# Layer-0 row summation: two row groups per trip, fp32 one-hot matmuls instead of three bf16 parts, and a lag of four groups

A Trainium2 kernel in raw Bass, reviewed for correctness before it was run.

## The reference

~~~python
import numpy as np
import jax
import jax.numpy as jnp
def _softmax(x, axis=-1):
    return jax.nn.softmax(x, axis=axis)
def _gelu(x):
    return jax.nn.gelu(x, approximate=True)
def _silu(x):
    return jax.nn.silu(x)
def _sigmoid(x):
    return jax.nn.sigmoid(x)
def _layernorm(x, axis=-1, eps=1e-05):
    m = jnp.mean(x, axis=axis, keepdims=True)
    v = jnp.var(x, axis=axis, keepdims=True)
    return (x - m) / jnp.sqrt(v + eps)
def _scatter_add(tgt, idx, src, axis=0):
    return tgt.at[idx].add(src)
def _segment_sum(src, seg, n):
    return jax.ops.segment_sum(src, seg, n)
kernel_name = 'mk_gnn_resnorm_d2_gnn_r8_fc3208'
def setup_inputs(seed: int=0):
    np.random.seed(seed)
    _w = jnp.asarray
    def _rec_inputs():
        import jax
        import jax.numpy as jnp
        _gk = jax.random.key(seed)
        x = -0.000202 + 1 * jax.random.normal(jax.random.fold_in(_gk, 1), (12500, 64), jnp.float32)
        src = jax.random.randint(jax.random.fold_in(_gk, 2), (400000,), 0, 12500, jnp.int32)
        dst = jnp.minimum((12500 * jax.random.uniform(jax.random.fold_in(_gk, 3), (400000,)) ** 2.0).astype(jnp.int32), 99999)
        _o = jnp.argsort(dst, stable=True)
        src = src[_o]
        dst = dst[_o]
        edge_weight = jax.random.uniform(jax.random.fold_in(_gk, 12), (400000,), jnp.float32, 0.0, 0.999999)
        edge_weight1 = 0.000452788 + 0.999756 * jax.random.normal(jax.random.fold_in(_gk, 13), (400000, 1), jnp.float32)
        return (x, src, dst, edge_weight, edge_weight1)
    x, src, dst, edge_weight, edge_weight1 = _rec_inputs()
    def _L0_gnn_setup():
        import jax, jax.numpy as jnp
        import numpy as np
        N_NODES = 12500
        N_EDGES = 200000
        D_IN = 64
        D_OUT = 64
        key = jax.random.key(seed)
        k1, k2, k3, k4 = jax.random.split(key, 4)
        x = jax.random.normal(k1, (N_NODES, D_IN), dtype=jnp.float32)
        edge_index = jax.random.randint(k2, (2, N_EDGES), 0, N_NODES, dtype=jnp.int64)
        edge_weight = jax.random.uniform(k3, (N_EDGES,), dtype=jnp.float32)
        W = jax.random.normal(k4, (D_OUT, D_IN), dtype=jnp.float32) * (1.0 / np.sqrt(D_IN))
        b = jnp.zeros((D_OUT,), dtype=jnp.float32)
        return {'x': x, 'edge_index': edge_index, 'edge_weight': edge_weight, 'W': W, 'b': b}
    _L0_gnn_all = _L0_gnn_setup()
    _L0_gnn_in = {k: v for k, v in _L0_gnn_all.items() if k in ('W', 'b')}
    del _L0_gnn_all
    def _L1_gnn_setup():
        import jax, jax.numpy as jnp
        import numpy as np
        N = 12500
        E = 200000
        ND = 64
        ED = 1
        HD = 128
        key = jax.random.key(seed)
        ks = jax.random.split(key, 12)
        x = jax.random.normal(ks[0], (N, ND), dtype=jnp.float32)
        edge_index = jax.random.randint(ks[1], (2, E), 0, N, dtype=jnp.int32)
        edge_attr = jax.random.normal(ks[2], (E, ED), dtype=jnp.float32)
        s1 = 1.0 / np.sqrt(2 * ND + ED)
        W1 = jax.random.uniform(ks[3], (HD, 2 * ND + ED), minval=-s1, maxval=s1, dtype=jnp.float32)
        b1 = jax.random.uniform(ks[4], (HD,), minval=-s1, maxval=s1, dtype=jnp.float32)
        s2 = 1.0 / np.sqrt(HD)
        W2 = jax.random.uniform(ks[5], (ND, HD), minval=-s2, maxval=s2, dtype=jnp.float32)
        b2 = jax.random.uniform(ks[6], (ND,), minval=-s2, maxval=s2, dtype=jnp.float32)
        sg = 1.0 / np.sqrt(ND)
        W_ih = jax.random.uniform(ks[7], (3 * ND, ND), minval=-sg, maxval=sg, dtype=jnp.float32)
        b_ih = jax.random.uniform(ks[8], (3 * ND,), minval=-sg, maxval=sg, dtype=jnp.float32)
        W_hh = jax.random.uniform(ks[9], (3 * ND, ND), minval=-sg, maxval=sg, dtype=jnp.float32)
        b_hh = jax.random.uniform(ks[10], (3 * ND,), minval=-sg, maxval=sg, dtype=jnp.float32)
        return {'x': x, 'edge_index': edge_index, 'edge_attr': edge_attr, 'W1': W1, 'b1': b1, 'W2': W2, 'b2': b2, 'W_ih': W_ih, 'b_ih': b_ih, 'W_hh': W_hh, 'b_hh': b_hh}
    _L1_gnn_all = _L1_gnn_setup()
    _L1_gnn_in = {k: v for k, v in _L1_gnn_all.items() if k in ('W1', 'b1', 'W2', 'b2', 'W_ih', 'b_ih', 'W_hh', 'b_hh')}
    del _L1_gnn_all
    return {'x': x, 'src': src, 'dst': dst, 'edge_weight': edge_weight, 'edge_weight1': edge_weight1, 'L0_gnn_W': _L0_gnn_in['W'], 'L0_gnn_b': _L0_gnn_in['b'], 'L1_gnn_W1': _L1_gnn_in['W1'], 'L1_gnn_b1': _L1_gnn_in['b1'], 'L1_gnn_W2': _L1_gnn_in['W2'], 'L1_gnn_b2': _L1_gnn_in['b2'], 'L1_gnn_W_ih': _L1_gnn_in['W_ih'], 'L1_gnn_b_ih': _L1_gnn_in['b_ih'], 'L1_gnn_W_hh': _L1_gnn_in['W_hh'], 'L1_gnn_b_hh': _L1_gnn_in['b_hh']}
def reference(x, src, dst, edge_weight, edge_weight1, L0_gnn_W, L0_gnn_b, L1_gnn_W1, L1_gnn_b1, L1_gnn_W2, L1_gnn_b2, L1_gnn_W_ih, L1_gnn_b_ih, L1_gnn_W_hh, L1_gnn_b_hh):
    import jax
    import jax.numpy as jnp
    def _L0_gnn_ref(x, edge_index, edge_weight, W, b):
        import jax, jax.numpy as jnp
        import numpy as np
        N_NODES = 12500
        N_EDGES = 200000
        D_IN = 64
        D_OUT = 64
        N = x.shape[0]
        loop = jnp.arange(N, dtype=edge_index.dtype)
        row = jnp.concatenate([edge_index[0], loop])
        col = jnp.concatenate([edge_index[1], loop])
        w = jnp.concatenate([edge_weight, jnp.ones((N,), dtype=x.dtype)])
        deg = jax.ops.segment_sum(w, row, num_segments=N)
        safe = jnp.where(deg > 0, deg, 1.0)
        dinv = jnp.where(deg > 0, safe ** (-0.5), 0.0)
        norm_w = dinv[row] * w * dinv[col]
        agg = jax.ops.segment_sum(norm_w[:, None] * x[col], row, num_segments=N)
        return agg @ W.T + b
    def _L1_gnn_ref(x, edge_index, edge_attr, W1, b1, W2, b2, W_ih, b_ih, W_hh, b_hh):
        import jax, jax.numpy as jnp
        import numpy as np
        N = 12500
        E = 200000
        ND = 64
        ED = 1
        HD = 128
        src, dst = (edge_index[0], edge_index[1])
        m = jnp.concatenate([x[src], x[dst], edge_attr], axis=-1)
        m = jax.nn.relu(m @ W1.T + b1) @ W2.T + b2
        aggr = jnp.zeros_like(x).at[dst].add(m)
        gi = aggr @ W_ih.T + b_ih
        gh = x @ W_hh.T + b_hh
        i_r, i_z, i_n = jnp.split(gi, 3, axis=-1)
        h_r, h_z, h_n = jnp.split(gh, 3, axis=-1)
        r = jax.nn.sigmoid(i_r + h_r)
        z = jax.nn.sigmoid(i_z + h_z)
        n = jnp.tanh(i_n + r * h_n)
        return (1.0 - z) * n + z * x
    edge_index = jnp.stack([src, dst])
    x = _layernorm(x + _L0_gnn_ref(x, edge_index, edge_weight, L0_gnn_W, L0_gnn_b), axis=-1)
    x = _layernorm(x + _L1_gnn_ref(x, edge_index, edge_weight1, L1_gnn_W1, L1_gnn_b1, L1_gnn_W2, L1_gnn_b2, L1_gnn_W_ih, L1_gnn_b_ih, L1_gnn_W_hh, L1_gnn_b_hh), axis=-1)
    return x
_drawn_inputs = setup_inputs
def setup_inputs(seed=0):
    import zlib
    import numpy as np
    out = dict(_drawn_inputs(seed))
    spreads = {'L0_gnn_b': (0.0, 0.1)}
    factors = {'edge_weight1': 4.724, 'L1_gnn_b_ih': 3.505, 'L1_gnn_b_hh': 4.923}
    for name, (base, spread) in spreads.items():
        noise = np.random.default_rng([zlib.crc32(name.encode()), seed]).standard_normal(out[name].shape)
        drawn = base * np.exp(spread * noise) if base else spread * noise
        out[name] = jnp.asarray(drawn.astype(out[name].dtype))
    for name, factor in factors.items():
        out[name] = (out[name] * factor).astype(out[name].dtype)
    return out
~~~

## The kernel before

This version passed the check below.

Parts that the change does not touch are left out, as marked.

~~~python
from contextlib import ExitStack
import concourse.bass as bass
from concourse import mybir
F32, BF16, I32 = mybir.dt.float32, mybir.dt.bfloat16, mybir.dt.int32
ALU, ACT = mybir.AluOpType, mybir.ActivationFunctionType
AX_X = mybir.AxisListType.X
P = 128
N, E, D, HD = 12500, 400000, 64, 128
NW = (N + P - 1) // P
LAST = N - (NW - 1) * P
TILES = E // P
G = 5
GE = G * P
NG = TILES // G
NB = 25
BT = TILES // NB
ROW = D + 1
NQ = (E + NW * (GE - 1)) // GE + 1
QP = 6
EPS = 1e-05
UB = 7
NU = NW // UB
S = 4
LAG = 3
NCOL = 4
C = 64
KB = (N + C - 1) // C
NB_ROWS = NW * P + C
AHEAD = 3
assert NG * (NW - 1) < 1 << 16 and NW <= 1 << 7
assert TILES == NG * G == NB * BT and NG == 5 * (NB * BT // 25) and NW % UB == 0 and NQ <= P * QP
def wait(eng, sem, value):
    if not isinstance(value, int) or value > 0:
        eng.wait_ge(sem, value)
def wait_alone(eng, sem, value, passed):
    eng.wait_ge(sem, value)
    eng.sem_inc(passed, 1)
def over_pairs(eng, n, body, first=0):
    body(0, 0, 0)
    body(1, 1, 0)
    with eng.Fori(1, n // 2) as i:
        body(i * 2, 0, i)
        body(i * 2 + 1, 1, i)
    if n % 2:
        body(n - 1, 0, n // 2)
# ... lines 46 to 48 left out
def is_within(m, ahead):
    return not isinstance(m, int) or m + ahead < NU
def over_groups(eng, n, body, load=None, slots=S):
    def turn(i, count):
        loaded = load(i * slots, count) if load else None
        for s in range(count):
# ... lines 55 to 60 left out
def last_of(g, s, use):
    return g - 1, (s - 1) % S, use if s else use - 1
def is_first(g):
    return isinstance(g, int) and g == 0
def cols(t, start, size):
    return t[:, bass.ds(start, size)]
def high_halves(ap):
    return ap.bitcast(BF16).rearrange("p (a b) -> p a b", b=2)[:, :, 1]
def split3(ap, n):
    return ap.rearrange("p (a b) -> p a b", a=n)
def program(nc, x, src, dst, w, attr, W, b, W1, b1, W2, b2, W_ih, b_ih, W_hh, b_hh, out, places, table, moved, tile_base, a_dram, x1_dram, x1T_dram, attr9, c_dram, b_dram, rel_table, base_dram):
    with ExitStack() as ctx:
        def sb(name, shape, dt):
            return ctx.enter_context(nc.sbuf_tensor(name, shape, dt))
# ... lines 75 to 100 left out
        W_T = sb("W_T", [D, D], F32)
# ... lines 102 to 117 left out
        attr_in_parts = ctx.enter_context(nc.semaphore("attr_parts_stored"))
# ... lines 119 to 129 left out
def constants(nc, lane_row, node_id, window_base, block_col, ident, before, before_bf, upto_bf, ones_bf, ones, eps, zero_bf):
    with ExitStack() as ctx:
        row_i = ctx.enter_context(nc.sbuf_tensor("row_i", [P, P], I32))
        node_i = ctx.enter_context(nc.sbuf_tensor("node_i", [P, NW], I32))
        base_i = ctx.enter_context(nc.sbuf_tensor("base_i", [P, NW], I32))
        block_i = ctx.enter_context(nc.sbuf_tensor("block_i", [P, KB], I32))
        made = ctx.enter_context(nc.semaphore("iotas_made"))
        lanes = ctx.enter_context(nc.semaphore("lanes_made"))
# ... lines 138 to 145 left out
        def _(dve):
# ... lines 147 to 150 left out
            dve.wait_ge(made, 1)
            dve.tensor_copy(lane_row[:, :], row_i[:, :]).then_inc(lanes, 1)
            dve.tensor_copy(window_base[:, :], base_i[:, :]).then_inc(lanes, 1)
            dve.tensor_copy(block_col[:, :], block_i[:, :])
# ... lines 155 to 161 left out
def weights(nc, ident, W, W1, W2, W_ih, W_hh, b, b1, b2, b_ih, b_hh, W_T, W1_T, c_row, W2_T, Wih_x, Whh_x,
            b_b, b1_b, b2_row):
    with ExitStack() as ctx:
        def sb(name, shape):
            return ctx.enter_context(nc.sbuf_tensor(name, shape, F32))
        W_s, W1_s, W2_s = sb("W_s", [D, D]), sb("W1_s", [HD, 2 * D + 1]), sb("W2_s", [D, HD])
        ih_s, hh_s = sb("ih_s", [D, 3, D]), sb("hh_s", [D, 3, D])
        ps = ctx.enter_context(nc.psum_tensor("ps_weights", [P, 4, 512], F32))
        loaded = ctx.enter_context(nc.semaphore("weights_loaded"))
        turned = ctx.enter_context(nc.semaphore("weights_turned"))
        cleared = ctx.enter_context(nc.semaphore("gru_cleared"))
        biases_in = ctx.enter_context(nc.semaphore("gru_biases_in"))
# ... lines 174 to 214 left out
def edge_columns(nc, src, dst, w, ident, src_cols, edge_cols):
    with ExitStack() as ctx:
        raw = ctx.enter_context(nc.sbuf_tensor("edge_raw", [BT, 2, 3, P], I32))
        part = ctx.enter_context(nc.sbuf_tensor("edge_part", [BT, 2, 2, P], I32))
        rows = ctx.enter_context(nc.sbuf_tensor("edge_rows", [BT, 2, NCOL, P], F32))
        ps = ctx.enter_context(nc.psum_tensor("ps_cols", [P, 2, 512], F32))
        raw_in = [ctx.enter_context(nc.semaphore(f"raw_in{s}")) for s in range(2)]
        parted = ctx.enter_context(nc.semaphore("parts_made"))
        rows_made = ctx.enter_context(nc.semaphore("rows_made"))
        turned = ctx.enter_context(nc.semaphore("cols_turned"))
        copied = ctx.enter_context(nc.semaphore("cols_copied"))
# ... lines 226 to 228 left out
        def _(sp):
            def load(i, s, use):
                wait(sp, rows_made, i - 1)
                for a, v in enumerate(views):
                    d = raw[:, s, a, :] if a < 2 else raw[:, s, a, :].bitcast(F32)
                    sp.dma_start(d, v[bass.ds(i * BT, BT), :]).then_inc(raw_in[s], 16)
            over_pairs(sp, NB, load)
        @block.vector
        def _(dve):
            def make(i, s, use):
                dve.wait_ge(raw_in[s], use * 48 + 48)
                wait(dve, turned, i - 1)
                dve.tensor_scalar(part[:, s, 0, :], raw[:, s, 0, :], 7, None, ALU.logical_shift_right).then_inc(parted, 1)
                dve.tensor_scalar(part[:, s, 1, :], raw[:, s, 0, :], P - 1, None, ALU.bitwise_and).then_inc(parted, 1)
                dve.tensor_copy(rows[:, s, 2, :], raw[:, s, 2, :].bitcast(F32))
                dve.tensor_copy(rows[:, s, 3, :], raw[:, s, 1, :])
                dve.wait_ge(parted, i * 2 + 2)
                dve.tensor_copy(rows[:, s, 0:2, :], part[:, s, :, :]).then_inc(rows_made, 1)
            over_pairs(dve, NB, make)
        @block.tensor
# ... lines 249 to 257 left out
        def _(act):
            def copy(i, s, use):
                act.wait_ge(turned, i + 1)
                act.activation(src_cols[:, :, bass.ds(i * BT, BT)], split3(ps[:, s, 0:2 * BT], 2), ACT.Copy)
                act.activation(edge_cols[:, :, bass.ds(i * BT, BT)], split3(ps[:, s, 2 * BT:4 * BT], 2), ACT.Copy).then_inc(copied, 1)
            over_pairs(act, NB, copy)
def steps_table(nc, dst, before, node_id, table, rel_table, base_dram, sums, step_tab, rel_tab, base_col, base_lane, q_tab):
    R = NG // G
    with ExitStack() as ctx:
        def sb(name, shape, dt):
            return ctx.enter_context(nc.sbuf_tensor(name, shape, dt))
# ... lines 269 to 280 left out
        ps = ctx.enter_context(nc.psum_tensor("ps_steps", [P, 512], F32))
        ids_in = ctx.enter_context(nc.semaphore("ids_in"))
        chain = ctx.enter_context(nc.semaphore("steps_chain"))
        widths = ctx.enter_context(nc.semaphore("widths_made"))
        summed = ctx.enter_context(nc.semaphore("widths_summed"))
        made = ctx.enter_context(nc.semaphore("steps_made"))
        kept = ctx.enter_context(nc.semaphore("steps_kept"))
        back = ctx.enter_context(nc.semaphore("steps_back"))
# ... lines 289 to 341 left out
def attribute_parts(nc, attr, c_row, c_parts, tables, attr9, c_dram, stored):
    with ExitStack() as ctx:
        wide = tables[:, 0:2 * 2 * TILES].bitcast(F32).rearrange("p (a b) -> p a b", a=2)
        parts = tables[:, 4 * TILES:7 * TILES].rearrange("p (a b) -> p a b", a=3)
        c_rest = ctx.enter_context(nc.sbuf_tensor("c_rest", [1, HD], F32))
        c_cut = ctx.enter_context(nc.sbuf_tensor("c_cut", [1, 3, HD], BF16))
        attr_in, c_kept, c_back = (ctx.enter_context(nc.semaphore(n)) for n in ("attr_in", "c_kept", "c_back"))
        chain, c_done, attr_done = (ctx.enter_context(nc.semaphore(n)) for n in ("parts_chain", "c_split", "attr_split"))
# ... lines 350 to 373 left out
def counts(nc, lane_row, ident, ones_bf, ones, before, tables, src_hi, src_lo, weight, moved, places, tile_base, sums, dinv, start_row, q_tab, attr_in_parts):
    ZG = 4
    BR = 5
    with ExitStack() as ctx:
        def sb(name, shape, dt):
            return ctx.enter_context(nc.sbuf_tensor(name, shape, dt))
        def sem(name):
            return ctx.enter_context(nc.semaphore(name))
# ... lines 382 to 384 left out
        ps = ctx.enter_context(nc.psum_tensor("ps_degrees", [P, 512], F32))
        ps_tile = ctx.enter_context(nc.psum_tensor("ps_tile_counts", [P, 2, 512], F32))
        ps_turn = ctx.enter_context(nc.psum_tensor("ps_counts_turned", [P, 2, 512], F32))
# ... lines 388 to 394 left out
        ps_sum = ctx.enter_context(nc.psum_tensor("ps_sum", [P, 512], F32))
# ... lines 396 to 439 left out
        def _(pool):
            pool.memset(zeros, 0.0).then_inc(zeroed, 1)
            pool.iota(q_i[:, :], [[GE, QP]], base=0, channel_multiplier=GE * QP).then_inc(q_ready, 1)
            pool.iota(steps_i[:, :], [[GE, NG + 1]], base=GE, channel_multiplier=0).then_inc(q_ready, 1)
            pool.memset(hi_weight[:, :, :, NW:], 0.0)
            def body(g, s, use, _):
                pool.wait_ge(hot_made, g + 1)
                wait(pool, used, g - (S - 1))
                pool.tensor_tensor(hi_weight[:, s, :, 0:NW], hi_hot[:, s, :, :],
                                   cols(weight, g * G, G).unsqueeze(2).to_broadcast([P, G, NW]), ALU.mult).then_inc(weighted, 1)
            over_groups(pool, NG, body)
        @block.vector
        def _(dve):
            def body(g, s, use, _):
                wait(dve, used, g - (S - 1))
                dve.tensor_tensor(hi_hot[:, s, :, :], lane_row[:, 0:NW].unsqueeze(1).to_broadcast([P, G, NW]),
                                  cols(src_hi, g * G, G).unsqueeze(2).to_broadcast([P, G, NW]), ALU.is_equal).then_inc(hot_made, 1)
                dve.tensor_tensor(lo_hot[:, s, :, :], lane_row[:, :].unsqueeze(1).to_broadcast([P, G, P]),
                                  cols(src_lo, g * G, G).unsqueeze(2).to_broadcast([P, G, P]), ALU.is_equal).then_inc(chain, 1)
            over_groups(dve, NG, body)
            n = NG
# ... lines 461 to 491 left out
            then(dve.tensor_scalar(padded[:, :], groups[:, :], float(GE), None, ALU.mult))
            dve.tensor_copy(padded_b[:, :], padded[:, 0:1].to_broadcast([NW, P])).then_inc(pads_made, 1)
            dve.wait_ge(starts_made, 1)
            dve.tensor_copy(q_f[:, :], q_i[:, :])
# ... lines 496 to 515 left out
        def _(pe):
            def body(g, s, use, _):
                first, last_one = is_first(g), isinstance(g, int) and g == NG - 1
                pe.wait_ge(hot_made, g + 1)
                wait(pe, evacuated, g - 1)
                for j in range(G):
# ... lines 522 to 540 left out
            for r in range(NB // BR):
                wait(pe, laid if r < 2 else split, NB // BR if r < 2 else r - 1)
                pe.matmul(ps_turn[0:BT, r % 2, 0:BR * NW], before[0:BT, 0:BT], by_tile[:, r * BR:(r + 1) * BR, :], start=True, stop=False)
                pe.matmul(ps_turn[0:BT, r % 2, 0:BR * NW], ones[0:BT, 0:BT], in_blocks[:, r * BR:(r + 1) * BR, :], start=False, stop=True).then_inc(running, 1)
def split_bf16(dve, then, value, rest, parts, last_sem):
    then(dve.tensor_copy(parts[0], value))
    then(dve.tensor_tensor(rest, value, parts[0], ALU.subtract))
    then(dve.tensor_copy(parts[1], rest))
    dve.tensor_tensor(parts[2], rest, parts[1], ALU.subtract).then_inc(last_sem, 1)
def scaled_nodes(nc, x, xs, dinv, tables, acc, node_id, base_col, base_lane):
    with ExitStack() as ctx:
# ... lines 552 to 554 left out
        cleared = ctx.enter_context(nc.semaphore("x_cleared"))
        x_in = ctx.enter_context(nc.semaphore("x_in"))
        chain = ctx.enter_context(nc.semaphore("y_chain"))
        done = ctx.enter_context(nc.semaphore("y_done"))
# ... lines 559 to 577 left out
def move_rows(nc, dst, lane_row, node_id, before_bf, ones_bf, src_hi, src_lo, weight,
              step_tab, tables, tile_base, moved):
    with ExitStack() as ctx:
        def sb(name, shape, dt):
            return ctx.enter_context(nc.sbuf_tensor(name, shape, dt))
        def sem(name):
            return ctx.enter_context(nc.semaphore(name))
# ... lines 585 to 592 left out
        ps_rows = ctx.enter_context(nc.psum_tensor("ps_rows", [P, 2, 512], F32))
        ps_mark = ctx.enter_context(nc.psum_tensor("ps_moved_mark", [P, 512], F32))
        ps_place = ctx.enter_context(nc.psum_tensor("ps_place", [P, 2, 512], F32))
# ... lines 596 to 605 left out
        def _(sp):
            def body(g, h, use, _):
                wait(sp, placed, g - 1)
                sp.dma_start(dst_rows[:, h, :], dst[bass.ds(g * GE, GE)].unsqueeze(0).to_broadcast([P, GE])).then_inc(rows_in[h], 16)
                sp.dma_start(base_rows[:, h, :], tile_base[:, bass.ds(g * (G * NW), G * NW)]).then_inc(rows_in[h], 16)
            over_groups(sp, NG, body, slots=2)
        @block.vector
        def _(dve):
# ... lines 614 to 624 left out
            def body(g, s, use, windows):
                h = s % 2
                dve.wait_ge(rows_in[h], use * 64 + (s // 2) * 32 + 32)
                wait(dve, gathered, g - 1)
                dve.tensor_scalar(dst_hot[:, h, :], dst_rows[:, h, :], cols(node_id, windows[s + 2][2], 1), None,
                                  ALU.is_equal).then_inc(hot_made, 1)
                def extra(x, win):
                    dve.wait_ge(extra_done, x + 1)
                    dve.tensor_scalar(dst_hot[:, 2, :], dst_rows[:, h, :], cols(node_id, win, 1), None,
                                      ALU.is_equal).then_inc(extra_made, 1)
                extra_windows(dve, windows[s + 2], extra)
                dve.tensor_tensor(hi_hot[:, h, :, :], lane_row[:, 0:NW].unsqueeze(1).to_broadcast([P, G, NW]),
                                  cols(src_hi, g * G, G).unsqueeze(2).to_broadcast([P, G, NW]), ALU.is_equal).then_inc(hi_made, 1)
                if not is_first(g):
                    read_places(*last_of(g, s, use))
# ... lines 640 to 642 left out
        def _(pe):
            pe_regs = [pe.alloc_register(f"move_pe{i}") for i in range(4)]
            pe.sem_inc(extra_done, 1)
            def body(g, h, use, windows):
                wait(pe, rows_ready, g - 1)
                def gather(slot, win, begins):
                    for j in range(G):
                        for i in range(3):
                            last = pe.matmul(ps_rows[:, h, j * D:(j + 1) * D], dst_hot[:, slot, j * P:(j + 1) * P],
                                             cols(parts, win * (3 * D) + i * D, D), start=begins and i == j == 0, stop=False, skip_group_check=True)
                    return last
                pe.wait_ge(hot_made, g + 1)
                gather(h, windows[h + 2][2], True)
                def extra(x, win):
                    pe.wait_ge(extra_made, x + 1)
                    gather(2, win, False).then_inc(extra_done, 1)
                extra_windows(pe, windows[h + 2], extra)
                pe.matmul(ps_mark[:, 0:1], ones_bf[:, :], ones_bf[:, 0:1], start=True, stop=True).then_inc(gathered, 1)
                wait(pe, read, g - 1)
                pe.wait_ge(rows_in[h], use * 32 + 32)
                pe.wait_ge(hi_made, g + 1)
                pe.matmul(ps_place[:, h, 0:G * NW], ones_bf[0:3, :], base_rows[:, h, :], start=True, stop=False)
# ... lines 665 to 667 left out
        def _(act):
            def body(g, s, use, _):
                act.wait_ge(gathered, g + 1)
                wait(act, scattered[s], use * (16 * G))
                for j in range(G):
                    act.activation(rows[:, s, j, 0:D], ps_rows[:, s % 2, j * D:(j + 1) * D], ACT.Copy, scale=cols(weight, g * G + j, 1))
                act.activation(rows[:, s, :, D], cols(src_lo, g * G, G), ACT.Copy).then_inc(rows_ready, 1)
            over_groups(act, NG, body)
        @block.gpsimd
        def _(pool):
            def body(g, s, use, _):
                pool.wait_ge(cast, g + 1)
                wait_alone(pool, rows_ready, g + 1, passed)
                for j in range(G):
                    pool.indirect_dma_start(out=moved[:, :], out_offset=bass.IndirectOffsetOnAxis(ap=place[:, s, j:j + 1], axis=0),
                                            in_=rows[:, s, j, :], in_offset=None).then_inc(scattered[s], 16)
            over_groups(pool, NG, body)
            for s in range(S):
                pool.wait_ge(scattered[s], 16 * G * ((NG - 1 - s) // S + 1))
def load_windows(eng, step_tab, regs, g0, count):
    eng.load(regs[0:count + 2], step_tab[0:1, bass.ds(g0, count + 2)])
    got = []
    for r in regs[0:count + 2]:
        v = eng.snap(r).with_bounds(min_val=0, max_val=(1 << 30) - 1)
        x0 = eng.snap(v & 0xFFFF)
        got.append((x0, eng.snap(x0 + (v >> 23)), window(eng.snap((v >> 16) & 127))))
    return got
def extra_windows(eng, windows, body):
    x0, x1, least = windows
    with eng.If(x0 < x1):
        with eng.Fori(x0, x1) as x:
            body(x, window(x - x0 + least + 1))
def window(value):
    return value.with_bounds(min_val=0, max_val=NW - 1)
def sum_moved(nc, lane_row, ones, q_tab, tables, moved, acc):
    SL = 8
    VT = 3
    with ExitStack() as ctx:
        def sb(name, shape, dt):
            return ctx.enter_context(nc.sbuf_tensor(name, shape, dt))
        def sem(name):
            return ctx.enter_context(nc.semaphore(name))
        rows = split3(tables[:, 0:2 * SL * G * ROW].bitcast(F32), SL)
        left = split3(tables[:, 2 * SL * G * ROW:2 * SL * G * (ROW + D)].bitcast(F32), SL)
        rest = sb("rows_rest", [P, SL, G * D], BF16)
        hot = sb("lane_hot", [P, SL, G, P], BF16)
        away = sb("lanes_away", [P, SL, G - VT, P], BF16)
        ps = ctx.enter_context(nc.psum_tensor("ps_moved", [P, SL, 512], F32))
        rows_in = [sem(f"moved_in{s}") for s in range(SL)]
        left_made, hot_made, away_made, act_hot_made = sem("left_made"), sem("lane_hot_made"), sem("away_made"), sem("act_hot_made")
        summed, added, cleared = sem("rows_summed"), sem("sums_added"), sem("sums_cleared")
        passed = sem("sum_moved_passed")
        block = ctx.enter_context(nc.Block())
        def high_rows(s):
            return split3(high_halves(rows[:, s, :]), G)[:, :, 0:D]
        @block.sync
        def _(sp):
            def body(q, s, use, _):
                wait(sp, summed, q - (SL - 1))
                sp.dma_start(rows[:, s, :], moved[bass.ds(q * GE, GE), :].rearrange("(p r) c -> p (r c)", p=P)).then_inc(rows_in[s], 16)
            over_groups(sp, NQ, body, slots=SL)
        @block.gpsimd
        def _(pool):
            def body(q, s, use, _):
                wait_alone(pool, rows_in[s], use * 16 + 16, passed)
                pool.tensor_tensor(split3(left[:, s, :], G), split3(rows[:, s, :], G)[:, :, 0:D], high_rows(s), ALU.subtract).then_inc(left_made, 1)
            over_groups(pool, NQ, body, slots=SL)
        @block.scalar
        def _(act):
            def near(s):
                act.activation(hot[:, s, VT:, :], away[:, s, :, :], ACT.Relu, bias=ones[:, 0:1], scale=-1.0).then_inc(act_hot_made, 1)
            def body(q, s, use, _):
                act.wait_ge(rows_in[s], use * 16 + 16)
                wait(act, act_hot_made, q - (SL - 1))
                for j in range(VT, G):
                    last = act.activation(away[:, s, j - VT, :], lane_row[:, :], ACT.Abs,
                                          bias=rows[:, s, j * ROW + D:j * ROW + D + 1], scale=-1.0)
                last.then_inc(away_made, 1)
                if not is_first(q):
                    act.wait_ge(away_made, q)
                    near((s - 1) % SL)
            over_groups(act, NQ, body, slots=SL)
            act.wait_ge(away_made, NQ)
            near((NQ - 1) % SL)
        @block.vector
        def _(dve):
            regs = [dve.alloc_register(f"sum_dve{i}") for i in range(SL + LAG)]
            def load(q0, count):
                dve.load(regs[0:count + LAG], q_tab[0:1, bass.ds(q0, count + LAG)])
                return [dve.snap(x).with_bounds(min_val=0, max_val=NW - 1) for x in regs[0:count + LAG]]
            def add(q, s, win):
                dve.wait_ge(summed, q + 1)
                wait(dve, added, q)
                here = cols(acc, win * D, D)
                dve.tensor_tensor(here, here, ps[:, s, 0:D], ALU.add).then_inc(added, 1)
            dve.memset(acc, 0.0).then_inc(cleared, 1)
            dve.wait_ge(cleared, 1)
            def body(q, s, use, wins):
                dve.wait_ge(rows_in[s], use * 16 + 16)
                dve.tensor_tensor(hot[:, s, 0:VT, :], lane_row[:, :].unsqueeze(1).to_broadcast([P, VT, P]),
                                  split3(rows[:, s, :], G)[:, 0:VT, D:D + 1].to_broadcast([P, VT, P]), ALU.is_equal)
                dve.wait_ge(left_made, q + 1)
                dve.tensor_tensor(rest[:, s, :], left[:, s, :], high_halves(left[:, s, :]), ALU.subtract).then_inc(hot_made, 1)
                if not (isinstance(q, int) and q < LAG):
                    add(q - LAG, (s - LAG) % SL, wins[s])
            over_groups(dve, NQ, body, load, slots=SL)
            wins = load(NQ - LAG, LAG)
            for i in range(LAG):
                add(NQ - LAG + i, (NQ - LAG + i) % SL, wins[LAG + i])
        @block.tensor
        def _(pe):
            def body(q, s, use, _):
                pe.wait_ge(hot_made, q + 1)
                pe.wait_ge(act_hot_made, q + 1)
                wait(pe, added, q - (SL - 1))
                for j in range(G):
                    parts = high_rows(s)[:, j, :], high_halves(left[:, s, :])[:, j * D:(j + 1) * D], rest[:, s, j * D:(j + 1) * D]
                    for i, part in enumerate(parts):
                        last = pe.matmul(ps[:, s, 0:D], hot[:, s, j, :], part, start=(i == j == 0), stop=(i == 2 and j == G - 1))
                last.then_inc(summed, 1)
            over_groups(pe, NQ, body, slots=SL)
def nodes(nc, ident, eps, weight, xs, dinv, acc, W_T, b_b, W1_T, b1_b, tables, a_dram, b_dram, x1_dram, x1T_dram):
    with ExitStack() as ctx:
        def sb(name, shape, dt=F32):
            return ctx.enter_context(nc.sbuf_tensor(name, shape, dt))
        def sem(name):
            return ctx.enter_context(nc.semaphore(name))
        scaled = sb("scaled", [P, UB, D])
        agg = sb("agg", [P, UB, D])
        aggT = sb("aggT", [D, UB * P])
        z = sb("z", [P, UB, D])
        stats = sb("stats", [P, UB, 6])
        mv = sb("mv", [P, UB, 2])
        std = sb("std", [P, UB])
        rstd = sb("rstd", [P, UB])
        x_new = sb("x_new", [P, 2, UB, D])
        xT = sb("xT", [D, 2, UB * P])
        a_out = tables[:, 0:4 * UB * HD].bitcast(F32).rearrange("p (a b c) -> p a b c", a=2, b=UB)
        b_out = tables[:, 4 * UB * HD:10 * UB * HD].rearrange("p (a b k c) -> p a b k c", a=2, b=UB, k=3)
        no_rows = sb("no_rows", [C, 3 * HD], BF16)
        b_f, b_rest = (weight[:, i * UB * HD:(i + 1) * UB * HD].rearrange("p (a b) -> p a b", a=UB) for i in range(2))
        ps_T = ctx.enter_context(nc.psum_tensor("ps_T", [P, 1024], F32))
        ps_z = ctx.enter_context(nc.psum_tensor("ps_z", [P, UB, D], F32))
        ps_ab = ctx.enter_context(nc.psum_tensor("ps_ab", [P, 8, 2 * HD], F32))
# ... lines 812 to 819 left out
        def _(dve):
            def in_chain(chain, m, steps):
                n = 0
                def then(instruction):
# ... lines 824 to 826 left out
                    instruction.then_inc(chain, 1)
                    wait_alone(dve, chain, m * steps + n, passed)
                return then
            def aggregate(m):
# ... lines 831 to 839 left out
            def body(m, s, use):
# ... lines 841 to 854 left out
                wait(dve, stored[s], use * 64)
                dve.tensor_tensor(x_new[:, s, :, :], z[:, :, :], rstd[:, :].unsqueeze(2).to_broadcast([P, UB, D]), ALU.mult).then_inc(normed, 1)
                if is_within(m, 1):
                    aggregate(m + 1)
                dve.wait_ge(halves, m + 1)
                wait(dve, b_split, m)
                dve.tensor_tensor(b_f[:, :, :], ps_ab[:, 0:UB, HD:], b1_b[:, :].unsqueeze(1).to_broadcast([P, UB, HD]), ALU.add).then_inc(b_read, 1)
                dve.wait_ge(b_read, m + 1)
                split_bf16(dve, in_chain(split_chain, m, 3), b_f[:, :, :], b_rest[:, :, :], [b_out[:, s, :, i, :] for i in range(3)], b_split)
            over_steps(dve, body)
        @block.scalar
        def _(act):
# ... lines 867 to 871 left out
            def body(m, s, use):
                act.wait_ge(varied, m + 1)
                act.activation(std[:, :], mv[:, :, 1], ACT.Sqrt, bias=eps[:, 0:1]).then_inc(rooted, 1)
                act.wait_ge(x_turned, m + 1)
                wait(act, stored[s], use * 64)
# ... lines 877 to 883 left out
        def _(pe):
            def project(m):
                wait(pe, x_copied, m)
                wait_alone(pe, made, m + 1, passed)
                for j in range(UB):
                    last = pe.transpose(ps_T[0:D, j * P:(j + 1) * P], agg[:, j, :], ident[:, :])
# ... lines 890 to 895 left out
            def body(m, s, use):
                wait_alone(pe, normed, m + 1, passed)
                for j in range(UB):
                    last = pe.transpose(ps_T[0:D, j * P:(j + 1) * P], x_new[:, s, j, :], ident[:, :])
# ... lines 900 to 909 left out
        def _(sp):
            def body(m, s, use):
                nodes_of = bass.ds(m * (UB * P), UB * P)
                sp.wait_ge(normed, m + 1)
                sp.dma_start(x1_dram[nodes_of, :].rearrange("(a p) c -> p a c", p=P), x_new[:, s, :, :]).then_inc(stored[s], 16)
                wait_alone(sp, x_copied, m + 1, passed)
                sp.dma_start(x1T_dram[:, nodes_of], xT[:, s, :]).then_inc(stored[s], 16)
                wait_alone(sp, a_copied, m + 1, passed)
                sp.dma_start(a_dram[nodes_of, :].rearrange("(a p) c -> p a c", p=P), a_out[:, s, :, :]).then_inc(stored[s], 16)
                wait_alone(sp, b_split, m + 1, passed)
                sp.dma_start(b_dram[nodes_of, :].rearrange("(a p) c -> p a c", p=P), b_out[:, s, :, :, :].rearrange("p a k b -> p a (k b)")).then_inc(stored[s], 16)
            sp.wait_ge(pad_made, 1)
# ... lines 922 to 925 left out
            sp.wait_ge(stored[1], 64 * (NU // 2))
def load_blocks(eng, rel_tab, regs, g0, count):
    n = count + 2
    eng.load(regs[0:n], rel_tab[0:1, 0, bass.ds(g0, n)])
# ... lines 930 to 943 left out
def messages(nc, dst, attr9, lane_row, node_id, base_col, base_lane, block_col, ones_bf, ones, src_flat, src_hi, src_lo, src_f, dst_f, c_parts, rel_tab, sums, counts_row, spare, a_dram, b_dram):
    with ExitStack() as ctx:
        def sb(name, shape, dt):
            return ctx.enter_context(nc.sbuf_tensor(name, shape, dt))
        def sem(name):
            return ctx.enter_context(nc.semaphore(name))
# ... lines 950 to 958 left out
        ps_pre = ctx.enter_context(nc.psum_tensor("ps_pre", [P, 2, 1024], F32))
        ps_sum = ctx.enter_context(nc.psum_tensor("ps_msum", [P, 3, 512], F32))
        ps_mark = ctx.enter_context(nc.psum_tensor("ps_mark", [P, 512], F32))
# ... lines 962 to 973 left out
        def _(sp):
            regs = [sp.alloc_register(f"msg_sp{i}") for i in range(2 * (S + 2))]
            def body(g, s, use, blocks):
                here = blocks[s + 2]
                wait(sp, gathered, g - (S - 1))
                sp.dma_start(dst_rows[:, s, :], dst[bass.ds(g * GE, GE)].unsqueeze(0).to_broadcast([C, GE])).then_inc(rows_in[s], 16)
                sp.dma_start(attr_rows[:, s, :], attr9[:, bass.ds(g * GE, GE)]).then_inc(rows_in[s], 16)
                sp.dma_start(b_rows[:, s, :], b_dram[bass.ds(here[2], C), :]).then_inc(rows_in[s], 16)
                def extra(x, k):
                    sp.wait_ge(extra_done, x + 1)
                    sp.dma_start(b_rows[:, S, :], b_dram[bass.ds(block_start(here[2], k), C), :]).then_inc(extra_in, 16)
                extra_blocks(sp, here, extra)
            over_groups(sp, NG, body, lambda g0, n: load_blocks(sp, rel_tab, regs, g0, n))
        @block.gpsimd
        def _(pool):
            def body(g, s, use, _):
                wait(pool, added, g - (S - 1))
                wait_alone(pool, indexed, g + 1, passed)
                for j in range(G):
                    pool.indirect_dma_start(out=a_rows[:, s, j, :], out_offset=None, in_=a_dram[:, :],
                                            in_offset=bass.IndirectOffsetOnAxis(ap=src_i[:, s, j:j + 1], axis=0)).then_inc(a_in[s], 16)
            over_groups(pool, NG, body)
        @block.vector
        def _(dve):
# ... lines 998 to 1008 left out
            def add_pre(g, s, use):
                dve.wait_ge(a_in[s], use * (16 * G) + 16 * G)
                dve.wait_ge(gathered, g + 1)
                wait(dve, summed, g - 1)
                dve.tensor_tensor(hidden[:, s % 2, :, :], split3(ps_pre[:, s % 2, 0:G * HD], G), a_rows[:, s, :, :],
                                  ALU.add).then_inc(added, 1)
            def sum_extras(g, blocks):
                def extra(x, k):
# ... lines 1017 to 1024 left out
            def keep_first(f, slot, blocks):
                dve.wait_ge(summed, f + 1)
                dve.wait_ge(kept, f + 1)
                add_sums(slot, blocks[2]).then_inc(kept, 1)
# ... lines 1029 to 1033 left out
            def body(g, s, use, blocks):
                h = s % 2
                dve.wait_ge(rows_in[s], use * 48 + 48)
                wait(dve, gathered, g - 1)
                dve.tensor_scalar(dst_hot[:, h, :], dst_rows[:, s, :], base_lane[0:C, bass.ds(g, 1)], None,
                                  ALU.is_equal).then_inc(hot_made, 1)
                def extra(x, k):
                    dve.wait_ge(extra_done, x + 1)
                    dve.tensor_tensor(hot_at[0:C, :], base_lane[0:C, bass.ds(g, 1)], block_col[0:C, bass.ds(k, 1)], ALU.add).then_inc(extra_at, 1)
                    dve.wait_ge(extra_at, x + 1)
                    dve.tensor_scalar(dst_hot[:, 2, :], dst_rows[:, s, :], hot_at[0:C, 0:1], None,
                                      ALU.is_equal).then_inc(extra_made, 1)
                extra_blocks(dve, blocks[s + 2], extra)
                if not is_first(g):
# ... lines 1048 to 1124 left out
def update(nc, eps, x1_dram, x1T_dram, sums, counts_row, tables, src_flat, edge_flat, W2_T, b2_row, Wih_x, Whh_x, out):
    HALF = UB * P // 2
    with ExitStack() as ctx:
        def sb(name, shape, dt=F32):
            return ctx.enter_context(nc.sbuf_tensor(name, shape, dt))
        def sem(name):
            return ctx.enter_context(nc.semaphore(name))
# ... lines 1132 to 1145 left out
        ps_ag = ctx.enter_context(nc.psum_tensor("ps_ag", [P, 2, 512], F32))
        ps_gates = ctx.enter_context(nc.psum_tensor("ps_gates", [P, 8, 4 * D], F32))
# ... lines 1148 to 1266 left out
INS = ["x", "src", "dst", "edge_weight", "edge_weight1", "L0_gnn_W", "L0_gnn_b", "L1_gnn_W1", "L1_gnn_b1", "L1_gnn_W2",
       "L1_gnn_b2", "L1_gnn_W_ih", "L1_gnn_b_ih", "L1_gnn_W_hh", "L1_gnn_b_hh"]
def kernel(**inputs):
# ... lines 1270 to 1274 left out
    for name in INS:
        a = np.ascontiguousarray(inputs[name])
        arrays[f"in_{name}"] = a
        args.append(nc.dram_tensor(f"in_{name}", a.shape, mybir.dt.from_np(a.dtype), kind="ExternalInput").ap())
    attr9 = nc.dram_tensor("attr_parts", (9, E), BF16, kind="Internal").ap()
    c_dram = nc.dram_tensor("c_parts_dram", (3, HD), BF16, kind="Internal").ap()
    x1_dram = nc.dram_tensor("x_after_layer0", (NW * P, D), F32, kind="Internal").ap()
    result = nc.dram_tensor("result", (N, D), F32, kind="ExternalOutput").ap()
    q_windows = nc.dram_tensor("q_windows", (P * QP,), I32, kind="Internal").ap()
    steps = nc.dram_tensor("steps", (NG,), I32, kind="Internal").ap()
    tile_base = nc.dram_tensor("tile_bases", (3, TILES * NW), BF16, kind="Internal").ap()
    moved = nc.dram_tensor("moved", (NQ * GE, ROW), F32, kind="Internal").ap()
    a_dram = nc.dram_tensor("a_half", (NW * P, HD), F32, kind="Internal").ap()
    x1T_dram = nc.dram_tensor("x_after_layer0_T", (D, NW * P), F32, kind="Internal").ap()
    b_dram = nc.dram_tensor("b_half", (NB_ROWS, 3 * HD), BF16, kind="Internal").ap()
    rel_table = nc.dram_tensor("rel_steps", (2, NG), I32, kind="Internal").ap()
    base_dram = nc.dram_tensor("group_bases", (NG,), F32, kind="Internal").ap()
# ... lines 1292 to 1295 left out
~~~

## The change

The change processes the moved rows two groups at a time, so one DMA, one VectorE comparison and one ScalarE pass serve ten rows per partition instead of five. It drops the split of each value into bf16 parts and the GpSimd stage. The one-hot matrix is kept in fp32 and multiplied directly with the fp32 rows. The group count is rounded up to an even number. Each trip adds the two PSUM sums of the pair two trips back, with `VT` dividing the one-hot work between VectorE and ScalarE.

~~~diff
--- before.py
+++ after.py
@@ -14,15 +14,16 @@
 NG = TILES // G
 NB = 25
 BT = TILES // NB
 ROW = D + 1
-NQ = (E + NW * (GE - 1)) // GE + 1
+NQ = ((E + NW * (GE - 1)) // GE + 2) // 2 * 2
+NP = NQ // 2
 QP = 6
 EPS = 1e-05
 UB = 7
 NU = NW // UB
 S = 4
-LAG = 3
+LAG = 4
 NCOL = 4
 C = 64
 KB = (N + C - 1) // C
 NB_ROWS = NW * P + C
@@ -699,94 +700,87 @@
             body(x, window(x - x0 + least + 1))
 def window(value):
     return value.with_bounds(min_val=0, max_val=NW - 1)
 def sum_moved(nc, lane_row, ones, q_tab, tables, moved, acc):
-    SL = 8
-    VT = 3
+    SP = 4
+    SL = 2 * SP
+    VT = 7
+    R = 2 * G
     with ExitStack() as ctx:
         def sb(name, shape, dt):
             return ctx.enter_context(nc.sbuf_tensor(name, shape, dt))
         def sem(name):
             return ctx.enter_context(nc.semaphore(name))
-        rows = split3(tables[:, 0:2 * SL * G * ROW].bitcast(F32), SL)
-        left = split3(tables[:, 2 * SL * G * ROW:2 * SL * G * (ROW + D)].bitcast(F32), SL)
-        rest = sb("rows_rest", [P, SL, G * D], BF16)
-        hot = sb("lane_hot", [P, SL, G, P], BF16)
-        away = sb("lanes_away", [P, SL, G - VT, P], BF16)
+        rows = tables[:, 0:2 * SP * R * ROW].bitcast(F32).rearrange("p (a b c) -> p a b c", a=SP, b=R)
+        hot = tables[:, 2 * SP * R * ROW:2 * SP * R * (ROW + P)].bitcast(F32).rearrange("p (a b c) -> p a b c", a=SP, b=R)
+        away = sb("lanes_away", [P, SP, R - VT, P], BF16)
         ps = ctx.enter_context(nc.psum_tensor("ps_moved", [P, SL, 512], F32))
-        rows_in = [sem(f"moved_in{s}") for s in range(SL)]
-        left_made, hot_made, away_made, act_hot_made = sem("left_made"), sem("lane_hot_made"), sem("away_made"), sem("act_hot_made")
+        rows_in = [sem(f"moved_in{s}") for s in range(SP)]
+        hot_made, away_made, act_hot_made = sem("lane_hot_made"), sem("away_made"), sem("act_hot_made")
         summed, added, cleared = sem("rows_summed"), sem("sums_added"), sem("sums_cleared")
-        passed = sem("sum_moved_passed")
         block = ctx.enter_context(nc.Block())
-        def high_rows(s):
-            return split3(high_halves(rows[:, s, :]), G)[:, :, 0:D]
         @block.sync
         def _(sp):
-            def body(q, s, use, _):
-                wait(sp, summed, q - (SL - 1))
-                sp.dma_start(rows[:, s, :], moved[bass.ds(q * GE, GE), :].rearrange("(p r) c -> p (r c)", p=P)).then_inc(rows_in[s], 16)
-            over_groups(sp, NQ, body, slots=SL)
-        @block.gpsimd
-        def _(pool):
-            def body(q, s, use, _):
-                wait_alone(pool, rows_in[s], use * 16 + 16, passed)
-                pool.tensor_tensor(split3(left[:, s, :], G), split3(rows[:, s, :], G)[:, :, 0:D], high_rows(s), ALU.subtract).then_inc(left_made, 1)
-            over_groups(pool, NQ, body, slots=SL)
+            def body(p, s, use, _):
+                wait(sp, summed, p * 2 - 2 * (SP - 1))
+                sp.dma_start(rows[:, s, :, :].rearrange("p (a r) c -> p a (r c)", a=2),
+                             moved[bass.ds(p * (2 * GE), 2 * GE), :].rearrange("(a p r) c -> p a (r c)", a=2, p=P)).then_inc(rows_in[s], 16)
+            over_groups(sp, NP, body, slots=SP)
         @block.scalar
         def _(act):
             def near(s):
                 act.activation(hot[:, s, VT:, :], away[:, s, :, :], ACT.Relu, bias=ones[:, 0:1], scale=-1.0).then_inc(act_hot_made, 1)
-            def body(q, s, use, _):
+            def body(p, s, use, _):
                 act.wait_ge(rows_in[s], use * 16 + 16)
-                wait(act, act_hot_made, q - (SL - 1))
-                for j in range(VT, G):
-                    last = act.activation(away[:, s, j - VT, :], lane_row[:, :], ACT.Abs,
-                                          bias=rows[:, s, j * ROW + D:j * ROW + D + 1], scale=-1.0)
+                wait(act, act_hot_made, p - (SP - 1))
+                for j in range(VT, R):
+                    last = act.activation(away[:, s, j - VT, :], lane_row[:, :], ACT.Abs, bias=rows[:, s, j, D:ROW], scale=-1.0)
                 last.then_inc(away_made, 1)
-                if not is_first(q):
-                    act.wait_ge(away_made, q)
-                    near((s - 1) % SL)
-            over_groups(act, NQ, body, slots=SL)
-            act.wait_ge(away_made, NQ)
-            near((NQ - 1) % SL)
+                if not is_first(p):
+                    act.wait_ge(away_made, p)
+                    near((s - 1) % SP)
+            over_groups(act, NP, body, slots=SP)
+            act.wait_ge(away_made, NP)
+            near((NP - 1) % SP)
         @block.vector
         def _(dve):
             regs = [dve.alloc_register(f"sum_dve{i}") for i in range(SL + LAG)]
-            def load(q0, count):
-                dve.load(regs[0:count + LAG], q_tab[0:1, bass.ds(q0, count + LAG)])
-                return [dve.snap(x).with_bounds(min_val=0, max_val=NW - 1) for x in regs[0:count + LAG]]
-            def add(q, s, win):
+            def load(p0, count):
+                dve.load(regs[0:2 * count + LAG], q_tab[0:1, bass.ds(p0 * 2, 2 * count + LAG)])
+                return [dve.snap(x).with_bounds(min_val=0, max_val=NW - 1) for x in regs[0:2 * count + LAG]]
+            def add(q, bank, win):
                 dve.wait_ge(summed, q + 1)
                 wait(dve, added, q)
                 here = cols(acc, win * D, D)
-                dve.tensor_tensor(here, here, ps[:, s, 0:D], ALU.add).then_inc(added, 1)
+                dve.tensor_tensor(here, here, ps[:, bank, 0:D], ALU.add).then_inc(added, 1)
             dve.memset(acc, 0.0).then_inc(cleared, 1)
             dve.wait_ge(cleared, 1)
-            def body(q, s, use, wins):
+            def body(p, s, use, wins):
+                late = not (isinstance(p, int) and p < 2)
+                bank = (2 * s - LAG) % SL
+                if late:
+                    add(p * 2 - LAG, bank, wins[2 * s])
                 dve.wait_ge(rows_in[s], use * 16 + 16)
                 dve.tensor_tensor(hot[:, s, 0:VT, :], lane_row[:, :].unsqueeze(1).to_broadcast([P, VT, P]),
-                                  split3(rows[:, s, :], G)[:, 0:VT, D:D + 1].to_broadcast([P, VT, P]), ALU.is_equal)
-                dve.wait_ge(left_made, q + 1)
-                dve.tensor_tensor(rest[:, s, :], left[:, s, :], high_halves(left[:, s, :]), ALU.subtract).then_inc(hot_made, 1)
-                if not (isinstance(q, int) and q < LAG):
-                    add(q - LAG, (s - LAG) % SL, wins[s])
-            over_groups(dve, NQ, body, load, slots=SL)
-            wins = load(NQ - LAG, LAG)
+                                  rows[:, s, 0:VT, D:ROW].to_broadcast([P, VT, P]), ALU.is_equal).then_inc(hot_made, 1)
+                if late:
+                    add(p * 2 - LAG + 1, bank + 1, wins[2 * s + 1])
+            over_groups(dve, NP, body, load, slots=SP)
+            wins = load(NP - 2, 2)
             for i in range(LAG):
                 add(NQ - LAG + i, (NQ - LAG + i) % SL, wins[LAG + i])
         @block.tensor
         def _(pe):
-            def body(q, s, use, _):
-                pe.wait_ge(hot_made, q + 1)
-                pe.wait_ge(act_hot_made, q + 1)
-                wait(pe, added, q - (SL - 1))
-                for j in range(G):
-                    parts = high_rows(s)[:, j, :], high_halves(left[:, s, :])[:, j * D:(j + 1) * D], rest[:, s, j * D:(j + 1) * D]
-                    for i, part in enumerate(parts):
-                        last = pe.matmul(ps[:, s, 0:D], hot[:, s, j, :], part, start=(i == j == 0), stop=(i == 2 and j == G - 1))
-                last.then_inc(summed, 1)
-            over_groups(pe, NQ, body, slots=SL)
+            def body(p, s, use, _):
+                pe.wait_ge(hot_made, p + 1)
+                for a in range(2):
+                    wait(pe, added, p * 2 + a - (SL - 1))
+                    for j in range(G):
+                        if a * G + j == VT:
+                            pe.wait_ge(act_hot_made, p + 1)
+                        last = pe.matmul(ps[:, 2 * s + a, 0:D], hot[:, s, a * G + j, :], rows[:, s, a * G + j, 0:D], start=j == 0, stop=j == G - 1)
+                    last.then_inc(summed, 1)
+            over_groups(pe, NP, body, slots=SP)
 def nodes(nc, ident, eps, weight, xs, dinv, acc, W_T, b_b, W1_T, b1_b, tables, a_dram, b_dram, x1_dram, x1T_dram):
     with ExitStack() as ctx:
         def sb(name, shape, dt=F32):
             return ctx.enter_context(nc.sbuf_tensor(name, shape, dt))
~~~

## The check

The check is the build for the chip, then a run in the instruction-level simulator with its race detector on. The run must end, and the outputs must be finite and agree with the reference within bounds. The ways it can end:

A. it passes
B. a data race: two accesses to the same memory (SBUF, PSUM or DRAM) that nothing orders, a PSUM bank conflict among them
C. a semaphore race: a wait that different increments can meet, or an increment or clear that is not ordered with a wait and can change what the wait sees
D. deadlock or hang: instructions wait on each other for ever, whether the build finds the cycle, the simulator stops, or the run times out
E. NaN or inf turns up in an output or on the way
F. wrong values: finite, but they differ from the reference by more than the check allows
G. a read of memory that was never written or still holds another tile's data, or an access out of bounds
H. the build refuses the kernel: no space, an operand or instruction that the hardware rules do not allow, or a check of the builder such as low-precision accumulation
I. the chip stops the program with an error

## The review, before the run

**Sizes.** The old `NQ` was 722 + 1 = 723. The new one is 724, so `NP` = 362. The moved buffer grows with `NQ`, and `NQ <= P * QP` holds (724 against 768). `over_groups` with four slots should give one integer turn, a loop, and a tail of two (362 % 4).

**Table views.** `rows` takes bf16 columns 0 to 5200 and `hot` takes 5200 to 15440. Viewed as F32 these are 4·10·65 and 4·10·128 elements, with even starts. `tables` is at least 7·3125 = 21875 wide. The region held scaled node parts that `move_rows` reads, and that phase has ended. SBUF use falls, because `rest` and the old `hot` go.

**Load DMA.** Both sides are [128, 2, 325]. In `"(a p r) c -> p a (r c)"`, r is 5, so each half keeps the layout of one old group. The last access ends at 361·1280 + 1280 = 463360 = `NQ * GE`.

**Reuse of rows and hot.** SP waits for `summed` at `p * 2 - 2 * (SP - 1)`. For p = 4 that is 2, which is both groups of p = 0. The final matmul follows `hot_made` and `act_hot_made`, so the VectorE and ScalarE reads of the slot are finished too. VectorE and ScalarE write `hot` only after `rows_in[s]` for that use, so the old matmul reads are ordered before the writes. Each `rows_in[s]` has one DMA in flight.

**Split of the one-hot.** VectorE writes entries 0 to 6 and ScalarE writes 7 to 9. PE waits for `act_hot_made` at `a * G + j == VT`, which is a = 1, j = 2. Entries 8 and 9 follow it in order. PE reads `rows` after `hot_made`, which follows VectorE's wait on the DMA.

**away.** ScalarE waits for `act_hot_made` at `p - (SP - 1)`, which covers the Relu pass of p − 4. That pass was issued in body p − 3, so the engine does not block itself.

**PSUM.** Banks are `2 * s + a`, which is q % 8, eight banks in all. PE waits for `added` at q − 7, so group q − 8 has been read. VectorE reads bank `(2 * s - LAG) % SL`: for s = 0 to 3 that is 4, 6, 0, 2, the banks of pair p − 2. Each bank holds one accumulation group, started at j = 0. The final adds use q % 8, with 720 in bank 0.

**Counts and progress.** There are two `summed` increments per trip, 724 in total. Adds before trip p number 2p − 4, matching the wait on `added`. The add at trip p needs PE to finish p − 2, whose VectorE one-hot is already issued and whose Relu pass comes in ScalarE body p − 1. No cycle appears.

**Window table.** `wins[2 * s]` is entry 2p, the window of 2p − `LAG` if the table has `LAG` leading entries, as the old indices imply. The epilogue reads entries 720 to 727, and `wins[LAG + i]` is entry 720 + 4 + i, which is correct. Twelve registers are needed and twelve are allocated. This assumes that the unshown code which fills `q_tab` is written in terms of `LAG` and `NQ`.

**Numerics.** One-hot times fp32 is at least as accurate as three bf16 parts. Both operands are F32. `away` holds integers up to 127, exact in bf16. Padding rows carry value 0 and lane 0 and add nothing.

**Least trusted place.** The clearing of `moved` in `counts` is unshown and uses `ZG = 4`. The old 723 left a remainder of 3 and the new 724 leaves 0. An unguarded remainder would make an empty slice or an unreachable count. A clear that stopped short would leave unwritten rows in group 723. The same doubt covers the width and the front padding of `q_tab`. The style elsewhere guards remainders (`if n % 2:`), and the old summation already used `LAG` symbolically. PE's register-valued waits now sit directly in front of fp32 matmuls, while `nodes` uses `wait_alone` before its transposes. That is a minor build doubt.

Chances: A 0.72, B 0.05, C 0.02, D 0.05, E 0.01, F 0.04, G 0.04, H 0.06, I 0.01.

Forecast: A.

## The result

The version passed the check. It also gave the right result on a Trainium2 chip.

## Why

The change turns some group counts into pair counts, while `summed` and `added` still count groups, so each wait must use the right unit. With `NQ` = 724, `NP` is 362, and both sides of every semaphore in `sum_moved` can be counted from the changed lines, provided that `over_groups`, which is partly left out, runs the trips in order and each once.

**Row and one-hot slots.** SP refills slot s after `wait(sp, summed, p * 2 - 2 * (SP - 1))`. For p = 4 the value is 2, and `summed` rises once per group, so both groups of p = 0 are done. VectorE and ScalarE write `hot` for a new use only after `rows_in[s]` for that use, so this one wait also protects the PE reads of `hot`. Had it stayed in pairs, as `p - (SP - 1)`, the value at p = 4 would be 1. The DMA could then overwrite the second group's rows while PE still read them (not run).

**The split one-hot.** VectorE makes entries 0 to 6 and ScalarE makes 7 to 9. PE waits for `act_hot_made` when `a * G + j == VT`, at a = 1, j = 2, before the first ScalarE entry. A wait one entry later would leave entry 7 unordered (not run). ScalarE's three `Abs` passes read `rows` before `away_made`. The Relu pass waits for that, so the last matmul of a pair also follows those reads.

**The `away` buffer.** ScalarE waits for `act_hot_made` at `p - (SP - 1)`, that is, for the Relu of p − 4. Code order puts that Relu in body p − 3, ahead of the wait, so the engine does not wait for its own later work.

**PSUM.** The eight banks are used as q % 8. PE waits for `added` at `p * 2 + a - (SL - 1)`, so group q − 8 has been read before its bank is started again. VectorE reads bank `(2 * s - LAG) % SL` and the next one: pairs 4 and 5, 6 and 7, 0 and 1, 2 and 3. `start=j == 0` opens one accumulation group per bank. The Trainium skill's page "PSUM — Partial Sum Buffer" says such a start clears bits over the whole bank, which is harmless here because no two open groups share one.

**The lag.** The loop adds groups 0 to 719 and the tail adds 720 to 723, so each `wait(dve, added, q)` meets exactly q earlier adds. With `LAG` = 3, the first late add would be group 1. VectorE would wait for one add with none made, and hang. At s = 1, `bank + 1` would be 8, outside the tensor (neither run).

**The even count.** With 723 groups, `NP` would be 361 and the loop would make 718 adds. The tail would start at group 719 and wait for 719 adds that never come (not run).

**The window table.** Trip p reads entry 2p for group 2p − 4. The tail's `load(NP - 2, 2)` reads entries 720 to 727 and uses 724 to 727. This agrees with `LAG` leading entries, the layout the earlier indices also implied, and 728 entries fit in `P * QP` = 768. The code that fills the table is left out. The right outputs show that the entries were right for every group that holds non-zero rows; a group of zeros adds nothing whichever window it names.

**The extra group.** Group 723 must have been written: the simulator fills memory that was never written with NaN, SP's last load reads all of the group's rows, and the check does not pass a read of memory that was never written or a NaN on the way. The clearing code is left out, so its coverage is known only from the passing result.

**Numerics.** Both operands are now fp32 and the bf16 split is gone. The outcome shows the error lies within the bounds. No error figure is printed, so the size of the margin is not settled. No run with a part left out is shown either.

## On a chip

A simulator pass alone leaves open how the chip rounds fp32 matmuls. The check's race detector already counts a PSUM bank conflict as a data race; the Trainium skill's PSUM page says the hardware reports one as an error instead of stalling. Here the chip run also gave the right result, and in the code `added` and `summed` keep the two engines apart in each bank; no timing or error margin is shown.

## The review in hindsight

The forecast of A was right. The deciding step was putting numbers into the waits and indices, in groups or pairs as each one counts: "For p = 4 that is 2, which is both groups of p = 0", then the banks 4, 6, 0, 2 and the tail entries 720 to 727. The check for a cycle, which placed the Relu of p − 2 in ScalarE body p − 1, closed the hang.

Two statements were firmer than their support. "One-hot times fp32 is at least as accurate as three bf16 parts" rests on no printed figure for fp32 matmul rounding. "Padding rows carry value 0 and lane 0" depends on clearing code that is left out, as the review itself noted later. The result bears out that neither did harm. The doubts about `ZG = 4`, the window table and PE's waits in front of fp32 matmuls were rightly kept small, and the build and both runs closed them.

## What to carry to other kernels

When a loop is changed to handle two units per trip, write down for each semaphore whether it counts units or trips, then evaluate every wait at the first reuse of a slot and in the tail. Check that the lag, the bank arithmetic, the peeled first trips and the padding of any lookup table all agree on the new numbers. Where two engines fill one buffer, find the exact index at which the reader waits for the second. A count rounded up to fit the pairing can add a group, so look for what initialises its memory.
